# A change to a kernel

A Trainium2 kernel in raw Bass. Each change is traced through the code before it is run; then its result is given, and at the end why.

## The inputs

From the reference program:

~~~python
kernel_name = 'mk_metaformer_d1_conv_nchw1024_r2_adc235'
~~~

The reference program's inputs, by name, type and shape:

~~~text
x: float32 [4, 512, 24, 24]
L0_conv_global_token: float32 [1, 1, 128]
L0_conv_in_proj_w: float32 [512, 128]
L0_conv_conv_w: float32 [256, 4]
L0_conv_conv_b: float32 [256]
L0_conv_x_proj_w: float32 [40, 256]
L0_conv_dt_proj_w: float32 [256, 8]
L0_conv_dt_proj_b: float32 [256]
L0_conv_A_log: float32 [256, 16]
L0_conv_D: float32 [256]
L0_conv_out_proj_w: float32 [128, 256]
L0_ffn_memory_tokens: float32 [256, 128, 512]
L0_ffn_memory_router: float32 [512, 256]
~~~

## The kernel

This version passes the check below. Parts that the changes do not touch are left out, as marked.

~~~python
from contextlib import ExitStack
import concourse.bass as bass
from concourse import mybir
from concourse.bass import ds
F32 = mybir.dt.float32
BF16 = mybir.dt.bfloat16
U32 = mybir.dt.uint32
ACT = mybir.ActivationFunctionType
ALU = mybir.AluOpType
P = 128
BATCH, DIM, HH, WW = 4, 512, 24, 24
Q = DIM // P
HALVES = 2
NS = 16
RANK = 8
TAPS = 4
HIST = TAPS - 1
ROWS = 4
CHUNKS = HH // ROWS
TOK = ROWS * WW
T = TOK * Q
UNITS = CHUNKS * BATCH
SLOT = HIST + T
TOPK = 8
MEM, MT = 256, 128
BC = 2 * NS
PARTS = 3
# ... lines 28 to 34 stand in the diff
    p = (1.28926229, 1.34076026, -1.527418, -0.43882777, 0.72873143, 0.06986066, 1.76617345)
    k = p[0] * p[5] * p[6]
    h1, h2 = 0.5 / p[5], 0.5 / p[6]
# ... lines 38 to 42 left out
NDVE = NS - NPOOL
HRING, MRING, CRING = 8, 4, 8
LAG = 3
GRP = 4
GROUPS = NS // GRP
XROW0 = 64
# ... lines 49 to 55 stand in the diff
    ctx = ExitStack()
    with ctx:
        def sb(name, shape, dt=F32):
            return ctx.enter_context(nc.sbuf_tensor(name, shape, dt))
        def sem(name):
            return ctx.enter_context(nc.semaphore(name))
# ... lines 62 to 69 left out
        U, DT, DTU = (UDTv[:, k] for k in range(3))
# ... lines 71 to 80 left out
        ZB = sb("ZB", [P, HALVES, T])
        DAS2 = sb("DAS2", [P, HALVES, T])
        GZ = sb("GZ", [P, HALVES, T])
        VV = sb("VV", [P, HALVES, T])
        PT = sb("PT", [DTROW, 2, T], BF16)
        PART = sb("PART", [DTROW, T], BF16)
        LESS = sb("LESS", [DTROW, PARTS - 1, DTROW], BF16)
        XDT0 = sb("XDT0", [P, 1])
        XDT = sb("XDT", [P, T])
        WT = sb("WT", [P, HALVES, TAPS, P])
        WZT = sb("WZT", [P, HALVES, P])
        XPT = sb("XPT", [P, HALVES, XP_M])
        DTW = sb("DTW", [P, HALVES, P])
# ... lines 94 to 98 left out
        CB_ = sb("conv_bias", [P, HALVES]); DV = sb("DV", [P, HALVES])
# ... lines 100 to 139 left out
        PP = ctx.enter_context(nc.psum_tensor("PP", [P, HALVES, 512], F32))
        STAT = PP[:, 1, 0:TOK]; STAT2 = PP[:, 0, 0:TOK]
        PPT = PP[:, :, 0:T]
# ... lines 143 to 154 left out
        conv_ready = sem("conv_ready")
        u_ready = sem("u_ready"); xp_ready = sem("xp_ready")
        hi_ready = sem("hi_ready"); res_ready = sem("res_ready"); res2_ready = sem("res2_ready"); mid_ready = sem("mid_ready")
        parts_ready = sem("parts_ready"); dtp_ready = sem("dtp_ready"); sp_chain = sem("sp_chain")
        relu_done = sem("relu_done"); fac_chain = sem("fac_chain"); fac1_ready = sem("fac1_ready"); fac1_square = sem("fac1_square"); fac2_ready = sem("fac2_ready"); m1_done = sem("m1_done"); dt_ready = sem("dt_ready"); dtu_ready = sem("dtu_ready")
        b_ready = sem("b_ready"); dbu_dve = sem("dbu_dve"); dbu_pool = sem("dbu_pool")
        rows_written = sem("rows_written")
        c_loaded = [sem(f"c_loaded{g}") for g in range(2)]; bs_loaded = sem("bs_loaded")
        da_ready = sem("da_ready"); das_ready = sem("das_ready"); scan_done = sem("scan_done"); car_saved = sem("car_saved")
        m_ready = sem("m_ready"); ysum_done = sem("ysum_done")
        z_ready = sem("z_ready"); z_copied = sem("z_copied")
        gz_ready = sem("gz_ready"); v_ready = sem("v_ready")
        op_ready = sem("op_ready"); x2_ready = sem("x2_ready")
        mean2_ready = sem("mean2_ready"); xc2_ready = sem("xc2_ready"); sq2_ready = sem("sq2_ready")
        var2_ready = sem("var2_ready"); ln2_done = sem("ln2_done"); rstd2_ready = sem("rstd2_ready")
        xh2_done = sem("xh2_done"); out_ready = sem("out_ready"); stored = sem("stored")
        f_pe = sem("f_pe"); f_act = sem("f_act"); f_dve = sem("f_dve")
        idx_ready = sem("idx_ready"); g_loaded = [sem(f"g_loaded{b}") for b in range(BATCH)]
        g_used = sem("g_used"); w_spread = sem("w_spread"); mix_copied = sem("mix_copied"); mix_turned = sem("mix_turned"); comb_done = sem("comb_done")
        half_u = sem("half_u"); half_dt = sem("half_dt"); xdt_ready = sem("xdt_ready")
        N_WLOADS = 8
# ... lines 176 to 192 stand in the diff
            return X[:, ds(j * T, T)].rearrange("p (q t) -> p q t", q=Q)
        def unit_seq(j):
            return XN[:, ds(j * SLOT + HIST, T)]
# ... lines 196 to 203 left out
        def at(J, unit):
            return isinstance(J, int) and J == unit
        def positive(eng, s, v):
            if isinstance(v, int) and v <= 0:
                return
            assert isinstance(v, int) or v.min_val > 0
            eng.wait_ge(s, v)
        def run_units(eng, step, first_main=None):
            def unit(J, par, main=True, front=True, back=True, conv=True, norm=True):
# ... lines 213 to 228 left out
        def _(sp):
# ... lines 230 to 232 left out
            sp.dma_start(CW[:, :, :], conv_w.rearrange("(k e) t -> e k t", e=P)).then_inc(wc_loaded, 16)
            sp.dma_start(WNAT, w_in.rearrange("(k e) c -> e k c", e=P)).then_inc(wc_loaded, 16)
            sp.dma_start(Xc[:, 0, 0], xv[0, :, 0]).then_inc(x_first[0], 16)
            sp.dma_start(OPNAT, op_w).then_inc(w_loaded, 16)
            sp.dma_start(XPNAT, xp_w).then_inc(w_loaded, 16)
            sp.dma_start(CB_[:, :], conv_b.rearrange("(k e) -> e k", e=P), allow_slow_non_contiguous=True).then_inc(w_loaded, 16)
            sp.dma_start(DV[:, :], dvec.rearrange("(k e) -> e k", e=P), allow_slow_non_contiguous=True).then_inc(w_loaded, 16)
            sp.dma_start(AE[:, :, :], a_log.rearrange("(k e) n -> e k n", e=P)).then_inc(w_loaded, 16)
            sp.dma_start(TKC, tok.rearrange("a b c -> c (a b)"), allow_slow_non_contiguous=True).then_inc(w_loaded, 16)
            sp.wait_ge(zeroed, 1)
            sp.dma_start(DTNAT[:, :, DTROW:XROWS],
                         dt_w.rearrange("(k e) r -> e k r", e=P)).then_inc(w_loaded, 16)
            sp.dma_start(DTNAT[:, :, XROWS:XROWS + 1],
                         dt_b.rearrange("(k e r) -> e k r", e=P, r=1), allow_slow_non_contiguous=True).then_inc(w_loaded, 16)
            for b in range(1, BATCH):
                sp.dma_start(Xc[:, 0, b], xv[0, :, b]).then_inc(x_first[b], 16)
            for c in range(1, CHUNKS):
                for b in range(BATCH):
# ... lines 251 to 256 stand in the diff
                rows = ROWS_D[p, NS + gi * GRP:NS + gi * GRP + GRP]
                sp.dma_start(CS[:, (gi % 2) * GRP:(gi % 2) * GRP + GRP],
                             rows.unsqueeze(0).broadcast_to([P, GRP, T])).then_inc(c_loaded[gi % 2], 16)
            def load_b(unit, p):
                sp.wait_ge(rows_written, 16 * (unit + 1))
                rows = ROWS_D[p, POOL_STATES[0]:POOL_STATES[-1] + 1:2]
                sp.dma_start(BS[:, :, :], rows.unsqueeze(0).broadcast_to([P, NPOOL, T])).then_inc(bs_loaded, 16)
            def store(c, b, k):
# ... lines 265 to 284 stand in the diff
                    sp.dma_start(ov[c, b], unit_seq(c * BATCH + b).rearrange("p (q t) -> p q t", q=Q))\
                        .then_inc(stored, 16)
            write_rows(0, 0)
            load_b(0, 0)
            load_c(0, 0, 0)
            spread(0, 0)
            for c in range(CHUNKS - 1):
                for b in range(BATCH):
                    spread(c * BATCH + b + 1, 1 - b % 2)
# ... lines 294 to 306 stand in the diff
            load_c(UNITS - 1, 1, 0)
            sp.wait_ge(g_used, 1)
            gather(2)
            store(CHUNKS - 1, 1, UNITS - 3)
            load_c(UNITS - 1, 1, 1)
            sp.wait_ge(g_used, 2)
# ... lines 313 to 321 left out
            sp.wait_ge(stored, 16 * (UNITS + 2 * BATCH))
        @block.gpsimd
        def _(pool):
# ... lines 325 to 342 left out
            for part in range(PARTS):
                pool.wait_ge(zeroed, 3 + part)
                pool.affine_select(out=SEL[:, :, :], in_=SEL[:, :, :], compare_op=ALU.not_equal, fill=1.0,
                                   base=-part * BC, pattern=[[-1, NS], [0, P]], channel_multiplier=1)\
                    .then_inc(zeroed if part < PARTS - 1 else sel_ready, 1)
# ... lines 348 to 358 left out
            def step(J, par, s, main, front, back, prev, conv, norm):
                f, k, g, N = J + 1, J - 1, J + 3, NS * J + s
                fp = kp = 1 - par
                if main and (s > 0 or prev) or (s == 0 and prev):
# ... lines 363 to 365 left out
                    pool.wait_ge(scan_done, 2 * N)
                    pool.wait_ge(c_loaded[g1 % 2], 16 * (GROUPS // 2 * unit1 + g1 // 2 + 1))
# ... lines 368 to 370 left out
                if main and s + 2 in POOL_STATES:
                    n2 = s + 2
                    pool.wait_ge(bs_loaded, 16 * (J + 1))
                    pool.wait_ge(dtu_ready, J + 1)
# ... lines 375 to 395 stand in the diff
            normalize(2)
            run_units(pool, step)
        @block.scalar
        def _(act):
            act.preload_act_table_set("natural_log_exp_and_others")
            act.wait_ge(const_ready, 7 + len(FIT_BIAS))
            def weights():
# ... lines 403 to 405 left out
                act.activation(A[:, :, :], A[:, :, :], ACT.Copy, scale=-1.0).then_inc(set_act, 1)
# ... lines 407 to 420 left out
            def decay(J, par, n, N, h):
                positive(act, scan_done, 2 * N - 1 + h)
                act.activation(DA[:, h, 0:T], DT[:, par, h], ACT.Exp, scale=A[:, h, n:n + 1])\
                    .then_inc(da_ready, 1)
            def decay_ahead(J, par, i):
                n = AHEAD[i]
                positive(act, scan_done, 2 * (NS * (J - 1) + n + 1))
# ... lines 428 to 465 stand in the diff
                    else:
                        unit, upar, n1 = J + 1, 1 - par, 0
                    if (s < NS - 1 or front) and n1 not in AHEAD:
                        if n1 == 0:
# ... lines 470 to 478 stand in the diff
                    act.wait_ge(scan_done, 2 * (N - 1))
                    act.activation(CAR[:, ds((unit + BATCH) * NS * HALVES + grp * GRP * HALVES, GRP * HALVES)]
# ... lines 481 to 540 stand in the diff
                    b, part = WEIGH[(J, s)]
                    if part == 0:
                        act.wait_ge(f_dve, 9)
                        if b == 1:
                            act.wait_ge(stored, 16 * (UNITS - 3))
                        if b >= 2:
                            act.wait_ge(dt_ready, UNITS)
                    for kk in range(4 * part, 4 * part + 4):
                        last = act.activation(WI[b][kk], IDENT[:, :], ACT.Copy,
                                              scale=WBC[:, b * TOPK + kk:b * TOPK + kk + 1])
                    last.then_inc(w_spread, 1)
                if (J, s) in MIXED:
                    b = MIXED[(J, s)]
                    act.wait_ge(g_used, b + 1)
# ... lines 555 to 561 stand in the diff
            def square(g):
                act.wait_ge(xc_ready, g + 1)
                positive(act, var_ready, g)
                act.activation(SQ[:, :, :], XC[:, :, :], ACT.Square).then_inc(sq_ready, 1)
            def deviation(g, stat):
                act.wait_ge(var_ready, g + 1)
                act.activation(LNV[:, :], stat, ACT.Ln, bias=EPSC[:, 0:1]).then_inc(ln_done, 1)
# ... lines 569 to 571 left out
            def prologue():
# ... lines 573 to 576 left out
                for h in range(HALVES):
                    act.wait_ge(conv_ready, h + 1)
                    act.activation(U[:, 0, h], PP[:, h, 0:T], ACT.Silu, bias=CB_[:, h:h + 1])\
                        .then_inc(u_ready if h else half_u, 1)
# ... lines 581 to 586 left out
                act.wait_ge(xp_ready, 1)
                act.activation(XDT[XROW0:XROWS, :], XQ[XROW0:XROWS, :], ACT.Copy).then_inc(xdt_ready, 1)
# ... lines 589 to 604 left out
                act.wait_ge(res2_ready, 1)
                act.activation(PT[:, 0], XQ[0:DTROW, :], ACT.Copy).then_inc(parts_ready, 1)
                act.wait_ge(fac_chain, 1)
                act.activation(SS[:, :, :], SR[:, :, :], ACT.Square, bias=FITB[:, 1:2]).then_inc(fac_chain, 1)
# ... lines 609 to 616 left out
                act.activation(SR[:, :, :], SR[:, :, :], ACT.Square, bias=FITB[:, 3:4]).then_inc(fac_chain, 1)
                act.wait_ge(set_act, 8)
                act.activation(TR, TL, ACT.Ln, bias=LOGB[:, 0:1], scale=1.0 / LOG_C).then_inc(set_act, 1)
                act.wait_ge(fac_chain, 3)
                act.activation(SR[:, :, :], SR[:, :, :], ACT.Square, bias=FITB[:, 4:5]).then_inc(fac2_ready, 1)
# ... lines 622 to 627 left out
                act.activation(TS, TR, ACT.Square, bias=LOGB[:, 1:2]).then_inc(set_act, 1)
                deviation(2, BB[:, 1, 0:TOK])
            def first_main():
# ... lines 631 to 638 stand in the diff
        def _(pe):
            pe.wait_ge(const_ready, 1)
            X0v = X[:, 0:BATCH * T].rearrange("p (b q t) -> p q b t", b=BATCH, q=Q)[:, :, :, 0]
            def spread_b(unit, par, n):
                before = NDVE * unit + dve_index(n)
# ... lines 644 to 651 stand in the diff
                        spread_b(J, par, s + 2)
                    elif s + 2 >= NS and front:
                        spread_b(J + 1, 1 - par, s + 2 - NS)
                if main and s >= LAG or prev and s < LAG:
                    n3 = (s - LAG) % NS
                    pe.wait_ge(m_ready, N - LAG + 1)
                    if s == LAG:
                        positive(pe, v_ready, J)
                    for h in range(HALVES):
# ... lines 661 to 680 stand in the diff
                        for h in range(HALVES):
                            pe.matmul(PP[:, 0, r1 * 2 * TOK:(r1 + 1) * 2 * TOK], OPT[:, h],
                                      VV[:, h].rearrange("p (h r w s) -> p r s h w", h=ROWS, r=2, w=WW)[:, r1],
                                      start=r1 == 0 and h == 0, stop=False, skip_group_check=True)
                    pe.matmul(PP[:, 0, 0:T], IDENT[:, :], unit_x(k).rearrange("p q t -> p (q t)"),
                              start=False, stop=True, skip_group_check=True).then_inc(op_ready, 1)
                if back and s == 5:
                    pe.wait_ge(x2_ready, k + 1)
# ... lines 689 to 740 stand in the diff
                    pe.wait_ge(mix_copied, b + 1)
# ... lines 742 to 748 stand in the diff
                        pe.wait_ge(x_loaded, 16 * (UNITS - BATCH))
                    if front:
                        pe.wait_ge(relu_done, f)
                    positive(pe, ln_done, g)
# ... lines 753 to 767 stand in the diff
                    if norm:
                        pe.wait_ge(ln_done, g + 1)
                    if at(J, ROUTE):
                        pe.wait_ge(f_dve, 3)
                    if at(J, COMB):
                        pe.wait_ge(comb_done, 3)
# ... lines 774 to 787 stand in the diff
                                pe.wait_ge(ln_done, g + 1)
                            else:
                                pe.wait_ge(f_act, 2)
                        last = pe.matmul(PP[:, h, 0:T], WT[:, h, tap], XN[:, ds((J + 2) * SLOT + tap, T)],
# ... lines 792 to 809 stand in the diff
                        last = pe.matmul(PP[:, h, 0:T], DTW[DTROW:XROWS + 1, h], XDT[DTROW:XROWS + 1, :],
                                         start=True, stop=True, tile_position=(DTROW, 0))
                    last.then_inc(dtp_ready, 1)
            def mean(g, stat):
                pe.wait_ge(x_first[g], 16)
                for q in range(Q):
                    last = pe.matmul(stat, MEANW[:, :], unit_x(g)[:, q], start=q == 0, stop=q == Q - 1)
                last.then_inc(mean_ready, 1)
# ... lines 818 to 822 left out
            def conv_half(unit, h):
# ... lines 824 to 826 left out
                last.then_inc(conv_ready, 1)
            def prologue():
# ... lines 829 to 863 left out
                pe.matmul(XQ[0:DTROW, :], LESS[:, 0], PART[:, :], start=False, stop=False,
                          skip_group_check=True).then_inc(res_ready, 1)
# ... lines 866 to 873 left out
                pe.matmul(XQ[0:DTROW, :], LESS[:, 1], PART[:, :], start=False, stop=True,
                          skip_group_check=True).then_inc(res2_ready, 1)
# ... lines 876 to 894 left out
        def _(dve):
# ... lines 896 to 910 left out
            def drive(unit, par, n, N):
                positive(dve, m_ready, N - HRING + 1)
                product = DA[:, :, 0:T] if n in AHEAD else HB[:, n % HRING]
                dve.wait_ge(car_saved, 4 * BATCH + 4 * unit + (n - HRING) // GRP + 1)
                dve.wait_ge(b_ready, NDVE * unit + dve_index(n) + 1)
                dve.tensor_tensor(product, DTU[:, par], over_halves(BB[:, dve_index(n) % 2, 0:T]), ALU.mult)\
                    .then_inc(dbu_dve, 1)
            def step(J, par, s, main, front, back, prev, conv, norm):
                f, k, g, N = J + 1, J - 1, J + 3, NS * J + s
                fp = kp = 1 - par
                if back and s == LAG - 1:
                    dve.wait_ge(ysum_done, NS * (k + 1))
                    dve.wait_ge(gz_ready, k + 1)
                    positive(dve, op_ready, k)
                    dve.tensor_tensor(VV[:, :, :], Yp[:, :, 0:T], GZ[:, :, :], ALU.mult).then_inc(v_ready, 1)
                if main:
                    if s + 1 < NS and s + 1 not in POOL_STATES and s + 1 not in AHEAD:
                        drive(J, par, s + 1, N + 1)
# ... lines 929 to 935 stand in the diff
                if main:
                    if s in POOL_STATES:
# ... lines 938 to 941 left out
                    for h in range(HALVES):
                        if s in AHEAD:
                            dve.wait_ge(das_ready, HALVES * (len(AHEAD) * J + AHEAD.index(s)) + h + 1)
# ... lines 945 to 948 left out
                        dve.tensor_tensor_scan(HB[:, s % HRING, h], factor, term,
                                               CAR[:, ds(J * NS * HALVES + s * HALVES + h, 1)],
                                               ALU.mult, ALU.add).then_inc(scan_done, 1)
# ... lines 952 to 967 stand in the diff
                    dve.wait_ge(f_dve, 3)
                    dve.max(TOP, SCO).then_inc(f_dve, 1)
# ... lines 970 to 976 stand in the diff
                    dve.tensor_scalar(WNM, WEX, WRC, None, ALU.mult).then_inc(f_dve, 1)
                    dve.wait_ge(f_dve, 7)
# ... lines 979 to 985 stand in the diff
                    dve.wait_ge(mean2_ready, k + 1)
                    positive(dve, out_ready, k)
# ... lines 988 to 994 stand in the diff
                                             op0=ALU.add, op1=ALU.mult).then_inc(m1_done, 1)
                    dve.wait_ge(relu_done, f)
                    dve.wait_ge(m1_done, 2 * f + 2)
                    dve.tensor_tensor(DT[:, fp], DT[:, fp], SE[:, :, :], ALU.add).then_inc(dt_ready, 1)
            def center(g, stat):
                dve.wait_ge(mean_ready, g + 1)
                positive(dve, xn_ready, g)
                dve.tensor_tensor(XC[:, :, :], unit_x(g), over_q(stat), ALU.subtract).then_inc(xc_ready, 1)
            def prologue():
# ... lines 1004 to 1008 left out
                dve.memset(LESS[:, :, :], 0.0).then_inc(less_set, 1)
# ... lines 1010 to 1076 left out
~~~

## The check

Each version is built for the chip and then run in the instruction-level simulator with its race detector on. The run must end, and the outputs must be finite and agree with the reference within bounds. A version can fail by a data race, a semaphore race, a deadlock, NaN or inf, wrong values, a read of memory that it has not written, or a refusal by the build. The simulator fills memory that was never written with NaN and refuses most reads of bytes that still belong to an earlier tile.

## Change 1, to the kernel above

~~~diff
--- before.py
+++ after.py
@@ -28,7 +28,7 @@
 DTROW = PARTS * BC
 XROWS = DTROW + RANK
 XP_M = XROWS
-AHEAD = (1, 2)
+AHEAD = (14, 15)
 EPS_C, EPS_T = 1e-6, 1e-5
 LOG_C, LOG_D, LOG_G, LOG_H = 0.34222454, 1.83313539, 0.33814541, 1.75319741 ** 2
 def fit_factors():
@@ -49,7 +49,7 @@
 def dve_index(n):
     return sum(1 for m in range(n) if m not in POOL_STATES)
 def da_index(unit, n):
-    return (NS - len(AHEAD)) * unit + (n if n < AHEAD[0] else n - len(AHEAD))
+    return (NS - len(AHEAD)) * unit + n - sum(1 for m in AHEAD if m < n)
 def pool_index(n):
     return POOL_STATES.index(n)
 def build(nc, x, tok, w_in, conv_w, conv_b, xp_w, dt_w, dt_b, a_log, dvec, op_w, mem, router, out):
@@ -176,17 +176,17 @@
         block = ctx.enter_context(nc.Block())
         ROUTE = UNITS - 3
         COMB = UNITS - 1
-        WEIGH = {(COMB - 1, 5): (0, 0), (COMB - 1, 6): (0, 1), (COMB - 1, 12): (1, 0), (COMB - 1, 13): (1, 1),
+        WEIGH = {(COMB - 1, 5): (0, 0), (COMB - 1, 6): (0, 1), (COMB - 1, 10): (1, 0), (COMB - 1, 12): (1, 1),
                  (COMB - 1, 14): (2, 0), (COMB - 1, 15): (2, 1), (COMB, 5): (3, 0), (COMB, 6): (3, 1)}
-        MIX = {(COMB - 1, 9): (0, 0), (COMB - 1, 10): (0, 1), (COMB - 1, 11): (0, 2), (COMB - 1, 12): (0, 3),
-               (COMB - 1, 13): (1, 0), (COMB - 1, 14): (1, 1), (COMB - 1, 15): (1, 2), (COMB, 0): (1, 3),
-               (COMB, 1): (2, 0), (COMB, 2): (2, 1), (COMB, 3): (2, 2), (COMB, 4): (2, 3),
-               (COMB, 10): (3, 0), (COMB, 11): (3, 1), (COMB, 12): (3, 2), (COMB, 13): (3, 3)}
-        MIXED = {(COMB - 1, 13): 0, (COMB, 1): 1, (COMB, 5): 2, (COMB, 14): 3}
-        TURN = {(COMB - 1, 14): 0, (COMB, 2): 1, (COMB, 6): 2, (COMB, 15): 3}
-        ADD = {(COMB - 1, 15): 0, (COMB, 3): 1, (COMB, 7): 2, (COMB, 15): 3}
-        def z_step(J, norm):
-            return 8 if at(J, COMB - 1) or at(J, COMB) else 12 if norm or at(J, ROUTE) else 10
+        MIX = {(COMB - 1, 9): (0, 0, 1), (COMB - 1, 10): (0, 1, 2), (COMB - 1, 11): (0, 2, 4),
+               (COMB - 1, 12): (1, 0, 1), (COMB - 1, 13): (1, 1, 2), (COMB - 1, 14): (1, 2, 3), (COMB - 1, 15): (1, 3, 4),
+               (COMB, 1): (2, 0, 1), (COMB, 2): (2, 1, 2), (COMB, 3): (2, 2, 3), (COMB, 4): (2, 3, 4),
+               (COMB, 10): (3, 0, 1), (COMB, 11): (3, 1, 2), (COMB, 12): (3, 2, 3), (COMB, 13): (3, 3, 4)}
+        MIXED = {(COMB - 1, 12): 0, (COMB, 0): 1, (COMB, 5): 2, (COMB, 14): 3}
+        TURN = {(COMB - 1, 13): 0, (COMB, 1): 1, (COMB, 6): 2, (COMB, 15): 3}
+        ADD = {(COMB - 1, 14): 0, (COMB, 2): 1, (COMB, 7): 2, (COMB, 15): 3}
+        def late(J):
+            return 2 if at(J, 0) else 0
         def comb_bank(b):
             return PP[:, 0 if b == 1 else 1]
         def unit_x(j):
@@ -251,6 +251,8 @@
                     sp.dma_start(Xc[:, c, b], xv[c, :, b]).then_inc(x_loaded, 16)
             def write_rows(f, p):
                 sp.wait_ge(hi_ready, f + 1)
+                if f >= 2:
+                    sp.wait_ge(c_loaded[1], 16 * (GROUPS // 2) * (f - 1))
                 sp.dma_start(ROWS_D[p], XDT[XROW0:DTROW, :]).then_inc(rows_written, 16)
             def load_c(unit, p, gi):
                 positive(sp, m_ready, NS * unit + GRP * (gi - 1))
@@ -265,20 +267,23 @@
                 sp.wait_ge(out_ready, k + 1)
                 sp.dma_start(ov[ds(c, 1), b].rearrange("c p q t -> (c p) q t"),
                              unit_seq(k).rearrange("p (q t) -> p q t", q=Q)).then_inc(stored, 16)
-            def spread(J, par, front=True):
-                load_c(J, par, 1)
-                if front:
-                    write_rows(J + 1, 1 - par)
-                load_c(J, par, 2)
-                load_c(J, par, 3)
-                if front:
-                    load_b(J + 1, 1 - par)
-                    load_c(J + 1, 1 - par, 0)
             def gather(b):
                 for k in range(TOPK):
                     m = sp.value_load(IDX[b:b + 1, k:k + 1], min_val=0, max_val=MEM - 1)
                     sp.dma_start(G[b % 2][:, k], mem[ds(m, 1)].rearrange("a t d -> (a t) d"))\
                         .then_inc(g_loaded[b], 16)
+            def spread(J, par):
+                load_c(J, par, 1)
+                if J == 0:
+                    write_rows(1, 1)
+                load_c(J, par, 2)
+                load_c(J, par, 3)
+                if J == ROUTE:
+                    sp.wait_ge(idx_ready, 1)
+                    gather(0)
+                load_b(J + 1, 1 - par)
+                load_c(J + 1, 1 - par, 0)
+                write_rows(J + 2, par)
             def store_routed(b):
                 sp.wait_ge(comb_done, b + 1)
                 for c in range(2):
@@ -294,13 +299,10 @@
                     store(c, b, c * BATCH + b)
             sp.dma_start(RW, router.rearrange("(p q) m -> p q m", q=Q)).then_inc(ffn_loaded, 16)
             spread(UNITS - 3, 1)
-            sp.wait_ge(idx_ready, 1)
-            gather(0)
             store(CHUNKS - 1, 0, UNITS - 4)
             load_c(UNITS - 2, 0, 1)
             sp.wait_ge(stored, 16 * (UNITS - 3))
             gather(1)
-            write_rows(UNITS - 1, 1)
             load_c(UNITS - 2, 0, 2)
             load_c(UNITS - 2, 0, 3)
             load_b(UNITS - 1, 1)
@@ -375,21 +377,21 @@
                     pool.wait_ge(car_saved, 4 * BATCH + 4 * J + (n2 - HRING) // GRP + 1)
                     pool.tensor_tensor(HB[:, n2 % HRING], DTU[:, par], over_halves(BS[:, pool_index(n2)]),
                                        ALU.mult).then_inc(dbu_pool, 1)
-                if front and s == 10:
+                if front and s == 9 + late(J):
                     pool.wait_ge(fac1_ready, f)
                     pool.tensor_tensor(SE[:, :, :], SE[:, :, :], SS[:, :, :], ALU.mult).then_inc(m1_done, 1)
                 if back and s == 11:
                     pool.wait_ge(rstd2_ready, k + 1)
                     pool.tensor_tensor(XC2[:, :, :], XC2[:, :, :], over_q(RSTD2[:, :]), ALU.mult)\
                         .then_inc(xh2_done, 1)
-                if front and s == 11:
+                if front and s == 12 + late(J):
                     pool.wait_ge(dt_ready, f + 1)
                     pool.tensor_tensor(DTU[:, fp], DT[:, fp], U[:, fp], ALU.mult).then_inc(dtu_ready, 1)
-                if back and s == 12:
+                if back and s == 13:
                     pool.wait_ge(xh2_done, k + 1)
                     pool.tensor_tensor(unit_seq(k).rearrange("p (q t) -> p q t", q=Q), XC2[:, :, :], unit_x(k),
                                        ALU.add).then_inc(out_ready, 1)
-                if norm and s == 15:
+                if norm and s == 10:
                     normalize(g)
             normalize(0)
             normalize(1)
@@ -428,38 +430,15 @@
                 for h in range(HALVES):
                     act.activation((DAS1, DAS2)[i][:, h], DT[:, par, h], ACT.Exp, scale=A[:, h, n:n + 1])\
                         .then_inc(das_ready, 1)
+            def copy_rows(u):
+                act.wait_ge(xp_ready, u + 1)
+                act.wait_ge(rows_written, 16 * u)
+                act.activation(XDT[XROW0:XROWS, :], PP[XROW0:XROWS, 1, 0:T], ACT.Copy)
+                act.wait_ge(parts_ready, u)
+                act.activation(PART[:, :], PP[0:DTROW, 1, 0:T], ACT.Copy).then_inc(hi_ready, 1)
             def step(J, par, s, main, front, back, prev, conv, norm):
-                f, k, g, N = J + 1, J - 1, J + 3, NS * J + s
+                f, k, g, c, N = J + 1, J - 1, J + 3, J + 2, NS * J + s
                 fp = kp = 1 - par
-                if s == 0 and (front or back):
-                    act.preload_act_table_set("silu_and_others")
-                    if front:
-                        act.wait_ge(conv_ready, 2 * f + 1)
-                        positive(act, ysum_done, NS * (f - 2) + 9)
-                        for h in range(HALVES):
-                            act.wait_ge(conv_ready, 2 * f + h + 1)
-                            last = act.activation(U[:, fp, h], PP[:, h, 0:T], ACT.Silu, bias=CB_[:, h:h + 1])
-                        last.then_inc(u_ready, 1)
-                    if back:
-                        act.wait_ge(z_copied, k + 1)
-                        positive(act, v_ready, k)
-                        act.activation(GZ[:, :, :], ZB[:, :, :], ACT.Silu).then_inc(gz_ready, 1)
-                    act.preload_act_table_set("natural_log_exp_and_others")
-                if back and s == 4:
-                    act.wait_ge(op_ready, k + 1)
-                    act.activation(unit_x(k).rearrange("p q t -> p (q t)"), PP[:, 0, 0:T], ACT.Copy).then_inc(x2_ready, 1)
-                if front and s == 4:
-                    act.wait_ge(res_ready, f + 1)
-                    act.activation(PART[:, :], PP[0:DTROW, 1, 0:T], ACT.Copy).then_inc(mid_ready, 1)
-                if front and s == 5:
-                    act.wait_ge(res2_ready, f + 1)
-                    act.activation(PT[:, fp], PP[0:DTROW, 1, 0:T], ACT.Copy).then_inc(parts_ready, 1)
-                if front and s == 3:
-                    act.wait_ge(xp_ready, f + 1)
-                    positive(act, parts_ready, f)
-                    act.activation(PART[:, :], PP[0:DTROW, 1, 0:T], ACT.Copy)
-                    positive(act, rows_written, 16 * f)
-                    act.activation(XDT[XROW0:XROWS, :], PP[XROW0:XROWS, 1, 0:T], ACT.Copy).then_inc(hi_ready, 1)
                 if main:
                     if s < NS - 1:
                         unit, upar, n1 = J, par, s + 1
@@ -470,9 +449,8 @@
                             act.wait_ge(dt_ready, unit + 1)
                         decay(unit, upar, n1, N + 1, 0)
                         decay(unit, upar, n1, N + 1, 1)
-                    if front and s >= NS - len(AHEAD):
-                        act.wait_ge(dt_ready, J + 2)
-                        decay_ahead(J + 1, 1 - par, s - NS + len(AHEAD))
+                    if s in (10, 11):
+                        decay_ahead(J, par, s - 10)
                 if s % GRP == 1 and (main and s > 1 or prev and s == 1):
                     grp = (s // GRP - 1) % GRP
                     unit = J if s > 1 else J - 1
@@ -481,60 +459,89 @@
                                    .rearrange("p (n h) -> p n h", h=HALVES),
                                    HB[:, (grp % 2) * GRP:(grp % 2) * GRP + GRP, :, T - 1], ACT.Copy)\
                         .then_inc(car_saved, 1)
-                if front and s == 6:
+                if main and s == 13:
+                    act.preload_act_table_set("silu_and_others")
+                    if conv:
+                        act.wait_ge(ysum_done, NS * J + 3)
+                        for h in range(HALVES):
+                            act.wait_ge(conv_ready, 2 * c + h + 1)
+                            last = act.activation(U[:, par, h], PP[:, h, 0:T], ACT.Silu, bias=CB_[:, h:h + 1])
+                        last.then_inc(u_ready, 1)
+                    if main:
+                        act.wait_ge(z_copied, J + 1)
+                        positive(act, v_ready, J)
+                        act.activation(GZ[:, :, :], ZB[:, :, :], ACT.Silu).then_inc(gz_ready, 1)
+                    act.preload_act_table_set("natural_log_exp_and_others")
+                if main and s == 9:
+                    act.wait_ge(z_ready, J + 1)
+                    act.activation(ZB[:, :, :], PPT, ACT.Copy).then_inc(z_copied, 1)
+                if back and s == 4:
+                    act.wait_ge(op_ready, k + 1)
+                    act.activation(unit_x(k).rearrange("p q t -> p (q t)"), PP[:, 0, 0:T], ACT.Copy).then_inc(x2_ready, 1)
+                if front and s == 0 + late(J):
+                    act.wait_ge(res_ready, f + 1)
+                    act.activation(PART[:, :], PP[0:DTROW, 1, 0:T], ACT.Copy).then_inc(mid_ready, 1)
+                if front and s == 1 + late(J):
+                    act.wait_ge(res2_ready, f + 1)
+                    act.activation(PT[:, fp], PP[0:DTROW, 1, 0:T], ACT.Copy).then_inc(parts_ready, 1)
+                if conv and s == 15:
+                    copy_rows(c)
+                if at(J, 0) and s == 1:
+                    copy_rows(1)
+                if front and s == 2 + late(J):
                     act.wait_ge(dtp_ready, f + 1)
                     positive(act, dt_ready, f)
                     act.activation(SE[:, :, :], PPT, ACT.Abs).then_inc(sp_chain, 1)
                     act.activation(DT[:, fp], PPT, ACT.Relu).then_inc(relu_done, 1)
+                if front and s == 3 + late(J):
                     act.wait_ge(sp_chain, 3 * f + 1)
                     act.activation(SE[:, :, :], SE[:, :, :], ACT.Exp, scale=-1.0).then_inc(sp_chain, 1)
-                if front and s == 7:
+                if front and s == 4 + late(J):
                     act.wait_ge(sp_chain, 3 * f + 2)
                     act.activation(SR[:, :, :], SE[:, :, :], ACT.Ln, bias=FITB[:, 0:1]).then_inc(sp_chain, 1)
-                if front and s == 7:
+                if front and s == 5 + late(J):
                     act.wait_ge(sp_chain, 3 * f + 3)
                     act.activation(SR[:, :, :], SR[:, :, :], ACT.Exp, scale=-1.0).then_inc(fac_chain, 1)
-                if front and s == 8:
+                if front and s == 6 + late(J):
                     act.wait_ge(fac_chain, 3 * f + 1)
                     act.activation(SS[:, :, :], SR[:, :, :], ACT.Square, bias=FITB[:, 1:2]).then_inc(fac_chain, 1)
+                if front and s == 7 + late(J):
                     act.wait_ge(fac_chain, 3 * f + 2)
                     act.activation(SS[:, :, :], SS[:, :, :], ACT.Square, bias=FITB[:, 2:3], scale=FIT_S)\
                         .then_inc(fac1_square, 1)
-                if front and s == 9:
+                if front and s == 8 + late(J):
                     act.wait_ge(fac1_square, f + 1)
                     act.activation(SS[:, :, :], SS[:, :, :], ACT.Identity, bias=FITB[:, 5:6], scale=-1.0)\
                         .then_inc(fac1_ready, 1)
-                if front and s == 10:
+                if front and s == 9 + late(J):
                     act.activation(SR[:, :, :], SR[:, :, :], ACT.Square, bias=FITB[:, 3:4]).then_inc(fac_chain, 1)
+                if front and s == 10 + late(J):
                     act.wait_ge(fac_chain, 3 * f + 3)
                     act.activation(SR[:, :, :], SR[:, :, :], ACT.Square, bias=FITB[:, 4:5]).then_inc(fac2_ready, 1)
-                if norm and s == 11:
+                if norm and s == 7:
                     act.wait_ge(var_ready, g + 1)
                     act.activation(LNV[:, :], STAT, ACT.Ln, bias=EPSC[:, 0:1]).then_inc(ln_done, 1)
                     act.wait_ge(ln_done, g + 1)
                     positive(act, xn_ready, g)
                     act.activation(RSTD[:, :], LNV[:, :], ACT.Exp, scale=-0.5).then_inc(rstd_ready, 1)
-                if main and s == z_step(J, norm) + (0 if norm or at(J, ROUTE) else 1):
-                    act.wait_ge(z_ready, J + 1)
-                    act.activation(ZB[:, :, :], PPT, ACT.Copy).then_inc(z_copied, 1)
                 if back and s == 6:
                     act.wait_ge(xc2_ready, k + 1)
                     act.activation(SQ2[:, :, :], XC2[:, :, :], ACT.Square).then_inc(sq2_ready, 1)
-                if back and s == (11 if main and not norm and not front or at(J, COMB - 1) else 9):
+                if back and s == 8:
                     act.wait_ge(var2_ready, k + 1)
                     act.activation(LNV2[:, :], STAT2, ACT.Ln, bias=EPST[:, 0:1]).then_inc(ln2_done, 1)
                     act.wait_ge(ln2_done, k + 1)
                     positive(act, out_ready, k)
                     act.activation(RSTD2[:, :], LNV2[:, :], ACT.Exp, scale=-0.5).then_inc(rstd2_ready, 1)
-                if at(J, ROUTE) and s == 9:
+                if at(J, ROUTE) and s == 4:
                     act.wait_ge(f_dve, 1)
                     act.activation(x0s, x0, ACT.Square).then_inc(f_act, 1)
-                if at(J, ROUTE) and s == 10:
+                if at(J, ROUTE) and s == 5:
                     act.wait_ge(f_pe, 2)
                     act.activation(r0, PP[:, 1, 0:BATCH], ACT.Ln, bias=EPST[:, 0:1]).then_inc(f_act, 1)
                     act.wait_ge(f_act, 2)
                     act.activation(r0, r0, ACT.Exp, scale=-0.5).then_inc(f_act, 1)
-                if at(J, ROUTE) and s == 13:
+                if at(J, ROUTE) and s == 8:
                     act.wait_ge(f_dve, 5)
                     act.activation(WEX, TOP, ACT.Exp, bias=NMX, accum_out=WSUM).then_inc(f_act, 1)
                 if (J, s) in WEIGH:
@@ -555,7 +562,7 @@
                     if b:
                         act.wait_ge(mix_turned, b)
                     act.activation(MIXT, comb_bank(b).rearrange("p (c q) -> p q c", q=Q), ACT.Copy).then_inc(mix_copied, 1)
-                if norm and s == 10:
+                if norm and s == 5:
                     act.wait_ge(xc_ready, g + 1)
                     positive(act, var_ready, g)
                     act.activation(SQ[:, :, :], XC[:, :, :], ACT.Square).then_inc(sq_ready, 1)
@@ -631,8 +638,12 @@
                 act.wait_ge(dt_ready, 1)
                 decay(0, 0, 0, 0, 0)
                 decay(0, 0, 0, 0, 1)
-                for i in range(len(AHEAD)):
-                    decay_ahead(0, 0, i)
+                act.preload_act_table_set("silu_and_others")
+                for h in range(HALVES):
+                    act.wait_ge(conv_ready, 2 + h + 1)
+                    last = act.activation(U[:, 1, h], PP[:, h, 0:T], ACT.Silu, bias=CB_[:, h:h + 1])
+                last.then_inc(u_ready, 1)
+                act.preload_act_table_set("natural_log_exp_and_others")
             prologue()
             run_units(act, step, first_main=first_main)
         @block.tensor
@@ -644,8 +655,17 @@
                 positive(pe, dbu_dve, before - 1)
                 pe.matmul(BB[:, dve_index(n) % 2, 0:T], SEL[:, n], PT[:, par], start=True, stop=True)\
                     .then_inc(b_ready, 1)
+            def project(u, upar):
+                pe.wait_ge(u_ready, u + 1)
+                for h in range(HALVES):
+                    last = pe.matmul(PP[0:XROWS, 1, 0:T], XPT[:, h], U[:, upar, h], start=h == 0, stop=h == 1)
+                last.then_inc(xp_ready, 1)
+            def take_high(u):
+                pe.wait_ge(hi_ready, u + 1)
+                pe.matmul(PP[0:DTROW, 1, 0:T], LESS[:, 0], PART[:, :], start=False, stop=False,
+                          skip_group_check=True).then_inc(res_ready, 1)
             def step(J, par, s, main, front, back, prev, conv, norm):
-                f, k, g, N = J + 1, J - 1, J + 3, NS * J + s
+                f, k, g, c, N = J + 1, J - 1, J + 3, J + 2, NS * J + s
                 fp = kp = 1 - par
                 if main:
                     if s + 2 < NS and s + 2 not in POOL_STATES:
@@ -661,20 +681,17 @@
                         last = pe.matmul(Yp[:, h, 0:T], IDENT[:, :], M[:, n3 % MRING, h],
                                          start=n3 == 0, stop=n3 == NS - 1)
                     last.then_inc(ysum_done, 1)
-                if main and s == 10:
+                if main and s == 4:
                     for h in range(HALVES):
                         pe.matmul(Yp[:, h, 0:T], DD[:, h], U[:, par, h], start=False, stop=False)
-                if front and s == 2:
-                    pe.wait_ge(u_ready, f + 1)
-                    for h in range(HALVES):
-                        last = pe.matmul(PP[0:XROWS, 1, 0:T], XPT[:, h], U[:, fp, h], start=h == 0, stop=h == 1)
-                    last.then_inc(xp_ready, 1)
+                if conv and s == 14:
+                    project(c, par)
+                if at(J, 0) and s == 0:
+                    project(1, 1)
                 if back and s == 3:
                     pe.wait_ge(v_ready, k + 1)
                     if front:
-                        pe.wait_ge(u_ready, f + 1)
-                    if at(J, ROUTE + 1):
-                        pe.wait_ge(f_dve, 9)
+                        pe.wait_ge(relu_done, f)
                     if at(J, COMB):
                         pe.wait_ge(comb_done, 2)
                     for r1 in range(2):
@@ -689,52 +706,49 @@
                     for q in range(Q):
                         last = pe.matmul(STAT2, MEANW[:, :], unit_x(k)[:, q], start=q == 0, stop=q == Q - 1)
                     last.then_inc(mean2_ready, 1)
-                if back and s == (10 if at(J, COMB - 1) or at(J, COMB) else 8):
-                    if front:
-                        pe.wait_ge(relu_done, f)
-                    if at(J, COMB - 1) or at(J, COMB):
-                        pe.wait_ge(z_copied, J + 1)
+                if back and s == 7:
                     pe.wait_ge(sq2_ready, k + 1)
                     for q in range(Q):
                         last = pe.matmul(STAT2, MEANW[:, :], SQ2[:, q], start=q == 0, stop=q == Q - 1)
                     last.then_inc(var2_ready, 1)
-                if at(J, ROUTE) and s == 8:
+                if at(J, ROUTE) and s == 3:
                     pe.wait_ge(relu_done, f)
                     for q in range(Q):
                         last = pe.matmul(PP[:, 1, 0:BATCH], MEANW[:, :], X0v[:, q], start=q == 0, stop=q == Q - 1)
                     last.then_inc(f_pe, 1)
-                if at(J, ROUTE) and s == 9:
+                if at(J, ROUTE) and s == 4:
                     pe.wait_ge(f_act, 1)
                     for q in range(Q):
                         last = pe.matmul(PP[:, 1, 0:BATCH], MEANW[:, :], x0s[:, q], start=q == 0, stop=q == Q - 1)
                     last.then_inc(f_pe, 1)
-                if at(J, ROUTE) and s == 11:
+                if at(J, ROUTE) and s == 6:
                     pe.wait_ge(f_dve, 2)
                     pe.wait_ge(ffn_loaded, 16)
                     for q in range(Q):
                         last = pe.matmul(PP[0:BATCH, 1, 0:MEM], x0[:, q], RW[:, q], start=q == 0, stop=q == Q - 1)
                     last.then_inc(f_pe, 1)
-                if at(J, ROUTE + 1) and s == 2:
+                if at(J, ROUTE + 1) and s == 0:
                     pe.wait_ge(f_dve, 8)
+                    pe.wait_ge(u_ready, UNITS)
                     pe.matmul(PP[:, 0, 0:BATCH * TOPK], ONE4[:, :], WDG.rearrange("p b k -> p (b k)"),
                               start=True, stop=True).then_inc(f_pe, 1)
                 if (J, s) in MIX:
-                    b, part = MIX[(J, s)]
-                    pe.wait_ge(w_spread, 2 * b + 1 + part // 2)
+                    b, part, to = MIX[(J, s)]
+                    pe.wait_ge(w_spread, 2 * b + 1 + (to - 1) // 2)
                     if part == 0:
                         if b == 0:
                             pe.wait_ge(z_copied, UNITS - 1)
                         if b == 1:
-                            pe.wait_ge(ln2_done, k + 1)
+                            pe.wait_ge(z_copied, UNITS - 1)
                         if b == 2:
                             pe.wait_ge(comb_done, 1)
                         if b == 3:
                             pe.wait_ge(z_copied, UNITS)
                         pe.wait_ge(g_loaded[b], 16 * TOPK)
-                    for kk in range(2 * part, 2 * part + 2):
+                    for kk in range(2 * part, 2 * to):
                         last = pe.matmul(comb_bank(b), WI[b][kk], G[b % 2][:, kk],
                                          start=kk == 0, stop=kk == TOPK - 1)
-                    if part == 3:
+                    if to == 4:
                         last.then_inc(g_used, 1)
                 if (J, s) in TURN:
                     b = TURN[(J, s)]
@@ -742,7 +756,7 @@
                     for q in range(Q):
                         last = pe.transpose(comb_bank(b)[:, q * P:(q + 1) * P], MIXT[:, q], IDENT[:, :])
                     last.then_inc(mix_turned, 1)
-                if norm and s == 9:
+                if norm and s == 4:
                     if isinstance(g, int) and g < BATCH:
                         pe.wait_ge(x_first[g], 16)
                     else:
@@ -753,15 +767,13 @@
                     for q in range(Q):
                         last = pe.matmul(STAT, MEANW[:, :], unit_x(g)[:, q], start=q == 0, stop=q == Q - 1)
                     last.then_inc(mean_ready, 1)
-                if norm and s == 11:
+                if norm and s == 6:
                     pe.wait_ge(sq_ready, g + 1)
                     for q in range(Q):
                         last = pe.matmul(STAT, MEANW[:, :], SQ[:, q], start=q == 0, stop=q == Q - 1)
                     last.then_inc(var_ready, 1)
-                if main and s == z_step(J, norm):
-                    if at(J, COMB - 1) or at(J, COMB):
-                        pe.wait_ge(xc2_ready, k + 1)
-                    elif back:
+                if main and s == 8:
+                    if back:
                         pe.wait_ge(ln2_done, k + 1)
                     if front:
                         pe.wait_ge(relu_done, f)
@@ -774,14 +786,14 @@
                     for h in range(HALVES):
                         last = pe.matmul(PP[:, h, 0:T], WZT[:, h], unit_seq(J), start=True, stop=True)
                     last.then_inc(z_ready, 1)
-                if conv and s >= 13:
-                    if s == 13:
+                if conv and 9 <= s < 13:
+                    if s == 9:
                         pe.wait_ge(xn_ready, J + 3)
                         if main:
                             pe.wait_ge(z_copied, J + 1)
                         elif front:
                             pe.wait_ge(relu_done, f)
-                    for m in range((s - 13) * 3, min((s - 13) * 3 + 3, HALVES * TAPS)):
+                    for m in range((s - 9) * 2, (s - 9) * 2 + 2):
                         h, tap = m // TAPS, m % TAPS
                         if m == TAPS:
                             if norm:
@@ -792,18 +804,18 @@
                                          start=tap == 0, stop=tap == TAPS - 1)
                         if tap == TAPS - 1:
                             last.then_inc(conv_ready, 1)
-                if front and s == 3:
-                    pe.wait_ge(hi_ready, f + 1)
-                    pe.matmul(PP[0:DTROW, 1, 0:T], LESS[:, 0], PART[:, :], start=False, stop=False,
-                              skip_group_check=True).then_inc(res_ready, 1)
-                if front and s == 4:
+                if conv and s == 15:
+                    take_high(c)
+                if at(J, 0) and s == 1:
+                    take_high(1)
+                if front and s == 0 + late(J):
                     pe.wait_ge(mid_ready, f + 1)
                     pe.matmul(PP[0:DTROW, 1, 0:T], LESS[:, 1], PART[:, :], start=False, stop=True,
                               skip_group_check=True).then_inc(res2_ready, 1)
-                if front and s == 6:
+                if front and s == 2 + late(J):
                     pe.wait_ge(hi_ready, f + 1)
-                    if back:
-                        pe.wait_ge(xc2_ready, k + 1)
+                    if at(J, ROUTE + 1):
+                        pe.wait_ge(f_dve, 9)
                     for h in range(HALVES):
                         if h == 1:
                             pe.wait_ge(parts_ready, f + 1)
@@ -929,7 +941,7 @@
                     elif s + 1 == NS and front:
                         dve.wait_ge(dtu_ready, J + 2)
                         drive(J + 1, 1 - par, 0, N + 1)
-                if norm and s == 10:
+                if norm and s == 5:
                     dve.wait_ge(mean_ready, g + 1)
                     positive(dve, xn_ready, g)
                     dve.tensor_tensor(XC[:, :, :], unit_x(g), over_q(STAT), ALU.subtract).then_inc(xc_ready, 1)
@@ -952,16 +964,16 @@
                     if s + 1 in AHEAD:
                         dve.wait_ge(scan_done, 2 * (N + 1))
                         drive(J, par, s + 1, N + 1)
-                if at(J, ROUTE) and s == 8:
+                if at(J, ROUTE) and s == 3:
                     dve.wait_ge(f_pe, 1)
                     dve.wait_ge(var_ready, UNITS)
                     dve.tensor_tensor(x0, X0v, PP[:, 1, 0:BATCH].unsqueeze(1).broadcast_to([P, Q, BATCH]),
                                       ALU.subtract).then_inc(f_dve, 1)
-                if at(J, ROUTE) and s == 10:
+                if at(J, ROUTE) and s == 5:
                     dve.wait_ge(f_act, 3)
                     dve.tensor_tensor(x0, x0, r0.unsqueeze(1).broadcast_to([P, Q, BATCH]), ALU.mult)\
                         .then_inc(f_dve, 1)
-                if at(J, ROUTE) and s == 11:
+                if at(J, ROUTE) and s == 6:
                     dve.wait_ge(f_pe, 3)
                     dve.wait_ge(xn_ready, UNITS)
                     dve.tensor_copy(SCO, PP[0:BATCH, 1, 0:MEM]).then_inc(f_dve, 1)
@@ -970,7 +982,7 @@
                     dve.wait_ge(f_dve, 4)
                     dve.tensor_scalar(NMX, TOP[:, 0:1], -1.0, None, ALU.mult).then_inc(f_dve, 1)
                     dve.max_index(IDX[:, :], TOP, SCO).then_inc(idx_ready, 1)
-                if at(J, ROUTE) and s == 14:
+                if at(J, ROUTE) and s == 9:
                     dve.wait_ge(f_act, 4)
                     dve.reciprocal(WRC, WSUM).then_inc(f_dve, 1)
                     dve.wait_ge(f_dve, 6)
@@ -979,7 +991,7 @@
                     dve.tensor_tensor(WDG, IDENT[0:BATCH, 0:BATCH].unsqueeze(2).broadcast_to([BATCH, BATCH, TOPK]),
                                       WNM.unsqueeze(1).broadcast_to([BATCH, BATCH, TOPK]), ALU.mult)\
                         .then_inc(f_dve, 1)
-                if at(J, ROUTE + 1) and s == 2:
+                if at(J, ROUTE + 1) and s == 0:
                     dve.wait_ge(f_pe, 4)
                     dve.tensor_copy(WBC, PP[:, 0, 0:BATCH * TOPK]).then_inc(f_dve, 1)
                 if back and s == 5:
@@ -988,7 +1000,7 @@
                     dve.tensor_tensor(XC2[:, :, :], unit_x(k), over_q(STAT2), ALU.subtract).then_inc(xc2_ready, 1)
                 if (J, s) in ADD:
                     add_routed(ADD[(J, s)])
-                if front and s == 11:
+                if front and s == 11 + late(J):
                     dve.wait_ge(fac2_ready, f + 1)
                     dve.wait_ge(m1_done, 2 * f + 1)
                     dve.scalar_tensor_tensor(out=SE[:, :, :], in0=SR[:, :, :], scalar=FIT_B, in1=SE[:, :, :],
~~~

### Trace

1. The diff, hunk by hunk.
- Constants: `AHEAD` moves from (1, 2) to (14, 15); `da_index` is generalised.
- Tables: `WEIGH`, `MIX` (now with an end index), `MIXED`, `TURN` and `ADD` shift; `z_step` goes; `late(J)` gives 2 at unit 0 and 0 elsewhere.
- SP: `write_rows` waits on `c_loaded[1]` for f >= 2; `spread` writes rows two units ahead and holds `gather(0)` at ROUTE.
- Pool: factor product to s = 9 + late, DTU to 12 + late, output to 13, normalize to 10.
- ACT: `copy_rows` (XDT, PART, `hi_ready`) at s = 15; Silu into U and GZ at 13; ZB copy at 9; DAS1/DAS2 at 10 and 11; the PART and PT copies at 0 and 1 + late and the softplus chain at 2..10 + late; norm work at 5 and 7; ROUTE work earlier; `first_main` adds U of unit 1.
- PE: `project` at 14, `take_high` at 15, skip matmul at 4, second residual at 0 + late, DTW matmul at 2 + late, STAT at 4 and 6, STAT2 at 7, z at 8, conv at 9..12. PP banks 0 and 1.
- DVE: norm subtraction at 5, ROUTE steps earlier, DT combination at 11 + late.

2. AHEAD. Is DA free when state 14's product goes into it? DVE runs `dve.wait_ge(scan_done, 2 * (N + 1))` after scan 13, then `drive`. ACT skips `decay` for n1 = 14 and 15. At s = 15, `decay` for the next unit's state 0 waits for `scan_done` 2(N+1)-1+h, which is scan 15 half h. DA is therefore free each time. For `das_ready`, unit 0 needs 1..4 and ACT issues four increments at s = 10 and 11. For n = 14, `car_saved` needs 16 + 4J + 2, reached by the save at s = 9. The decay order 0..13 fits the new `da_index`. This closes.

3. ROWS_D reuse. `write_rows(2, 0)` replaces unit 0's rows. `load_c(1, 1, 0)` before it waits for `m_ready` 12, so unit 0's groups 0 to 2 have been consumed. Group 3 is covered by `c_loaded[1]` >= 32, the two loads gi = 1 and 3. A middle trip, J = 10, writes rows 12 with `c_loaded[1]` >= 352, the 22 increments of units 0 to 10. The last is J = 21 with unit 23 and parity 1. This closes.

4. U reuse. ACT at unit J, s = 13 writes `U[:, par, h]` for unit J+2 over unit J's values. PE reads unit J's values with `DD` at s = 4. The wait `ysum_done, NS * J + 3` needs n3 = 2, issued at s = 5 after the `DD` matmuls; matmuls complete in program order, as the Trainium skill says in its TensorE page. `project` waits on `u_ready`, so it cannot overwrite bank 1 before the Silu read. This closes.

5. PART and XDT. `copy_rows(2)` at J = 0, s = 15 waits for `xp_ready` 3, `rows_written` 32 (rows 0 and 1) and `parts_ready` 2. PE issues `project(2)` at s = 14, and `parts_ready` 2 comes at s = 3 in unit 0. No cycle arises among these.

6. PP in a middle unit, such as J = 10, late = 0. PE issues the DTW matmuls at s = 2 and ACT does Abs and Relu at s = 2. OP at s = 3 and STAT at s = 4 both wait for `relu_done` f. STAT2 follows at 5 and 7, z at 8, conv at 9. Each wait refers to an earlier PE step. This order is sound.

7. PP in unit 0, late = 2. The DTW block `if front and s == 2 + late(J):` runs at s = 4, and so does the norm block `if norm and s == 4:`. Which one does PE issue first? In `step` the norm block comes first, before z, conv, `take_high` and the second residual; the DTW block is last.

8. At J = 0, s = 4 the norm block contains `if front: pe.wait_ge(relu_done, f)` with f = 1. `relu_done` is incremented by ACT at s = 2 + late = 4, after `act.wait_ge(dtp_ready, f + 1)`, that is 2. The increment to 2 is the DTW block's `last.then_inc(dtp_ready, 1)`, behind the norm block in PE's own program. PE waits for ACT and ACT for a matmul that PE has not reached.

9. Could the prologue have raised `relu_done` to 1? Some of its ACT lines are left out, so this is tested against the passing order. There, DTW ran at s = 6 and the J = 0 norm block at s = 9 overwrote STAT in bank 1 with `relu_done` 1 as the guard. No `back` work exists at J = 0. The other PE wait near it, `m_ready` for state 6, reaches only the ACT decay issued at s = 5, before Relu at s = 6. With a prologue increment, nothing printed would order unit 1's Relu read before that overwrite. DVE also waits `relu_done, f` for unit f, while `dtp_ready`, `parts_ready` and `hi_ready`, which the prologue does count, use f + 1. So `relu_done` counts from unit 1.

10. Could either block be absent at J = 0? `normalize(0)`, `(1)` and `(2)` come ahead of the units on Pool, so g = 3 is normalised in unit 0 and norm holds there. Front holds because unit 1's factors are needed. `late(J)` is 2 only for an integer J of 0; `project(1, 1)` and `copy_rows(1)` hang on the same test, so unit 0 has to be traced as an integer. If it were not, `xp_ready` 2 would not come at that unit either.

11. Remaining places. `MIX` for b = 0 uses k ranges 0-1, 2-3 and 4-7; its last part waits for `w_spread` 2, given at (COMB-1, 6). `gather(0)` in `spread(ROUTE)` waits for `idx_ready`, now raised at s = 6, and `load_c(J, par, 3)` ahead of it needs only `m_ready` 16J + 8. The ROUTE chain uses bank 1 at s = 3 to 6, and z at 8 waits for `f_dve` 3. No other fault stands out.

12. Weighing: the cycle in steps 7 and 8 is met in the first unit on every schedule, with PE stopped at `relu_done` 1 and ACT at `dtp_ready` 2. The remaining doubt is the unseen prologue increment, which step 9 argues against. The forecast is a deadlock in unit 0.

Verdict before the run: it deadlocks (chance of passing: 10 in 100).

### Result

The version deadlocked.

~~~text
DeadlockException: Deadlock detected!
simulate(): machine quiescent with 5 timeline(s) still parked — deadlock:
  Core 0: PE waits for ACT, ACT waits for PE.
  Core 0: PE is stuck at I-6461 (EventSemaphore, just before kernel.py:768): relu_done (Sem134) is 0 and must be >= 1. ACT I-3311 (Activation, kernel.py:495) would add 1, but comes 2 instructions after I-3309, where ACT is stuck; 22 more instructions would add to it.
  Core 0: ACT is stuck at I-3309 (EventSemaphore, just before kernel.py:494): dtp_ready (Sem132) is 1 and must be >= 2. PE I-6469 (Matmult, kernel.py:822) would add 1, but comes 6 instructions after I-6461, where PE is stuck; 22 more instructions would add to it.
  Core 0: PL is stuck at I-998 (EventSemaphore, just before kernel.py:371): scan_done (Sem151) is 10 and must be >= 12. DVE I-9705 (TensorScalarPtr, kernel.py:961) would add 1, but comes 3 instructions after I-9700, where DVE is stuck; 757 more instructions would add to it.
  Core 0: SP is stuck at I-98 (DMACopy, kernel.py:260): m_ready (Sem153) is 5 and must be >= 8. PL I-999 (TensorTensor, kernel.py:371) would add 1, but comes 1 instruction after I-998, where PL is stuck; 378 more instructions would add to it.
  Core 0: DVE is stuck at I-9700 (EventSemaphore, just before kernel.py:947): mean_ready (Sem116) is 3 and must be >= 4. PE I-6465 (Matmult, kernel.py:768) would add 1, but comes 4 instructions after I-6461, where PE is stuck; 20 more instructions would add to it.
~~~

## Trying a fix

Steps 7 and 8 found it: at J = 0, s = 4, PE I-6461 is the norm block's `relu_done` wait (0, needs 1), while ACT I-3309 needs `dtp_ready` 2 (now 1) from PE I-6469, the later DTW block. In unit 0, STAT must start one step later.

~~~diff
--- before.py
+++ after.py
@@ -757,5 +757,5 @@
                         last = pe.transpose(comb_bank(b)[:, q * P:(q + 1) * P], MIXT[:, q], IDENT[:, :])
                     last.then_inc(mix_turned, 1)
-                if norm and s == 4:
+                if norm and s == (5 if at(J, 0) else 4):
                     if isinstance(g, int) and g < BATCH:
                         pe.wait_ge(x_first[g], 16)
~~~

At J = 0, PE now issues DTW at s = 4 and STAT at s = 5; ACT reaches Relu at s = 4, needing only scan 4. The subtraction and square at 5, variance at 6 and Ln at 7 still follow the mean in order, ahead of z at 8. Other units are unchanged. The main risk is a second fault later in the run, hidden so far, perhaps over buffers whose declarations are left out. Chance of passing: 66 in 100.

The patched version passed the check.

The run confirms that starting the mean at s = 5 in unit 0 breaks the cycle; the patched version was not run on a chip. The patch cures the fault and gives up unit 0's step between the mean and its subtraction. "STAT must start one step later" is too strong: DTW issued ahead of that wait would do. "needing only scan 4" is false: Relu also waits for `dtp_ready` 2.

## Why change 1 failed

The deciding rule comes from the code and the message: an engine passes its waits in program order. Before the change, the DTW block also stood last in PE's `step`, but it ran at s = 6, ahead of the norm block at s = 9. In later units s = 2 precedes s = 4.

A chip would hang too: the Trainium skill's page on hangs names unsatisfiable semaphore waits as a cause, and its TensorE page lets only LDWEIGHTS be pulled ahead, while matmuls stay in order.

The trace in hindsight. Steps 7 and 8 decided it, with the right pair of waits and the right unit.

Step 9 is false in "The other PE wait near it, `m_ready` for state 6", which counts one such wait: `spread_b` also has `positive(pe, dbu_dve, before - 1)`, and the norm block itself waits on `x_first` and `ln_done`. The conclusion stands. Step 9 inferred the prologue's count around left-out lines; the message's `relu_done` of 0 settles that the prologue does not raise it. The stop in unit 0 also settles step 10's doubt that front, norm and `late` hold there.

The trace named no second fault. The patched version keeps the lines of steps 2 to 5 and 11, and passes in the simulator.

To carry over. When a change moves blocks to other steps of a software pipeline, write out the order in which each engine now issues its blocks, in the shifted first unit too, and check that no block waits, through another engine, on a block that its own engine issues later. Where two blocks share a step, the printed order decides which one comes first.
